# Graph aggregation layer, then masked multi-head attention, both with layer normalisation

A Trainium2 kernel in Tile, and a series of changes to it. Each change is traced through the code, then its result is given.

The fast path handles two batch elements per group: attention for group `g` is interleaved with the graph layer for group `g + 1`. Products with weight factors are built from F32R parts (a head, a low part and a difference), and weight factors stream through a ring of buffers in the FIFO order of `queue` and `coming`. TensorE multiplies into PSUM banks, ScalarE evicts, exponentiates and cuts heads, VectorE adds, transposes blocks and gathers statistics, and GpSimd subtracts low parts and multiplies by inverse denominators. Most instructions pass through `in_order`, which keeps program order on each engine, while Tile supplies semaphores and hands out the slots of each tag. A flag computed from the totals selects a general path when the unshifted softmax is not safe.

## The inputs

The reference program's inputs, by name, type and shape:

~~~text
x: float32 [64, 256, 512]
adj: int32 [256, 256]
L0_gnn_W: float32 [512, 1024]
L0_gnn_b: float32 [512]
L1_gnn_Wq: float32 [512, 512]
L1_gnn_bq: float32 [512]
L1_gnn_Wk: float32 [512, 512]
L1_gnn_bk: float32 [512]
L1_gnn_Wv: float32 [512, 512]
L1_gnn_bv: float32 [512]
L1_gnn_Wo: float32 [512, 512]
L1_gnn_bo: float32 [512]
~~~

## The kernel

This version passes the check below. Parts that the changes do not touch are left out, as marked.

~~~python
from contextlib import ExitStack
import concourse.bass as bass
import concourse.tile as tile
from concourse import mybir
from concourse.masks import make_identity
from concourse._compat import with_exitstack
F32 = mybir.dt.float32
F32R = mybir.dt.float32r
I32 = mybir.dt.int32
AF = mybir.ActivationFunctionType
ALU = mybir.AluOpType
AX = mybir.AxisListType
PSUM = bass.MemoryType.PSUM
P = 128
EPS = 1e-5
MASK = -3e38
LIMIT = 1e25
def load_weights(nc, pool, w, name):
    t = pool.tile([P, w.shape[0] // P, w.shape[1]], F32, tag=name, name=name)
    nc.scalar.dma_start(out=t, in_=w.rearrange("(c p) o -> p c o", p=P))
    return t
def transposed_graph(nc, a, aT, ident, pool, tag="tr"):
    NT = a.shape[1]
    for jc in range(NT):
        pt = pool.tile([P, 512], F32, tag=tag, name="pt_a")
# ... lines 26 to 28 left out
def layernorm(nc, small, mhalf, t):
    st = small.tile([P, 6], F32, tag="st", name="st")
    nc.vector.bn_stats(st, t)
    mv = small.tile([P, 2], F32, tag="mv", name="mv")
    nc.vector.bn_aggr(mv, st)
    ve = small.tile([P, 1], F32, tag="ve", name="ve")
    nc.vector.tensor_scalar(ve, mv[:, 1:2], EPS, None, ALU.add)
    rstd = small.tile([P, 1], F32, tag="rstd", name="rstd")
    nc.gpsimd.tensor_tensor(rstd, ve, mhalf, ALU.pow)
    nc.vector.tensor_scalar(t, t, mv[:, 0:1], rstd, ALU.subtract, ALU.mult)
def general_path(tc, x, adj, wiT, wjT, b0, wqT, bq, wkT, bk, wvT, bv, woT, bo, out):
    nc = tc.nc
    B, N, D = x.shape
    NT, NC, DH = N // P, D // P, 64
    with ExitStack() as ctx:
        const = ctx.enter_context(tc.tile_pool(name="g_const", bufs=1))
        work = ctx.enter_context(tc.tile_pool(name="g_work", bufs=1))
        small = ctx.enter_context(tc.tile_pool(name="g_small", bufs=2))
        psum = ctx.enter_context(tc.tile_pool(name="g_psum", bufs=2, space=PSUM))
        ident = const.tile([P, P], F32, name="g_ident")
        make_identity(nc, ident)
        mhalf = const.tile([P, 1], F32, name="g_mhalf")
# ... lines 51 to 55 left out
        for n, b in (("b0", b0), ("bv", bv), ("bo", bo)):
            bias[n] = const.tile([P, D], F32, name="g_" + n)
            nc.sync.dma_start(out=bias[n], in_=b.to_broadcast([P, D]))
        for n, b in (("bq", bq), ("bk", bk)):
            bias[n] = const.tile([P, NC], F32, name="g_" + n)
            nc.sync.dma_start(out=bias[n], in_=b)
        adj_i = const.tile([P, NT, N], I32, name="g_adj")
        nc.sync.dma_start(out=adj_i, in_=adj.rearrange("(t p) j -> p t j", p=P))
        a = const.tile([P, NT, N], F32, name="g_a")
        nc.vector.tensor_copy(a, adj_i)
        aT = const.tile([P, NT, N], F32, name="g_aT")
        transposed_graph(nc, a, aT, ident, psum)
        deg = const.tile([P, NT], F32, name="g_deg")
        nc.vector.tensor_reduce(deg, a, AX.X, ALU.add)
        maskb = const.tile([P, NT, N], F32, name="g_maskb")
        nc.vector.tensor_scalar(maskb, a, 0.0, MASK, ALU.is_equal, ALU.mult)
        with tc.For_i(0, B, 1) as i:
            xb = work.tile([P, NT, D], F32, tag="x", name="g_x")
            nc.sync.dma_start(out=xb, in_=x[bass.ds(i, 1)].rearrange("b (t p) d -> p (b t) d", p=P))
            xd = work.tile([P, NT, D], F32, tag="xd", name="g_xd")
            for t in range(NT):
                nc.vector.tensor_scalar(xd[:, t, :], xb[:, t, :], deg[:, t:t + 1], None, ALU.mult)
            def transposed(src, name):
                dst = work.tile([P, NC, N], F32, tag=name, name=name)
                for c in range(NC):
                    pt = psum.tile([P, 512], F32, tag="tr", name="g_pt")
                    for t in range(NT):
                        nc.tensor.transpose(pt[:, t * P:(t + 1) * P], src[:, t, c * P:(c + 1) * P], ident)
                    nc.scalar.copy(dst[:, c, :], pt[:, :N])
                return dst
            xdT = transposed(xd, "g_xdT")
            axT = work.tile([P, NC, N], F32, tag="axT", name="g_axT")
            for c in range(NC):
                pa = psum.tile([P, 512], F32, tag="mm", name="g_pa")
# ... lines 90 to 93 left out
            h = work.tile([P, NT, D], F32, tag="h", name="g_h")
            for t in range(NT):
                ts = slice(t * P, (t + 1) * P)
                po = psum.tile([P, 512], F32, tag="mm", name="g_po")
# ... lines 98 to 106 left out
            qT = work.tile([P, NC, N], F32, tag="qT", name="g_qT")
            kT = work.tile([P, NC, N], F32, tag="kT", name="g_kT")
            for dst, w, b in ((qT, wq_sb, bias["bq"]), (kT, wk_sb, bias["bk"])):
                for oc in range(NC):
                    pq = psum.tile([P, 512], F32, tag="mm", name="g_pq")
# ... lines 112 to 115 left out
            v = work.tile([P, NT, D], F32, tag="v", name="g_v")
            for t in range(NT):
                pv = psum.tile([P, 512], F32, tag="mm", name="g_pv")
# ... lines 119 to 122 left out
            aoT = work.tile([P, NC, N], F32, tag="aoT", name="g_aoT")
            for hd in range(2 * NC):
                pr, j = divmod(hd, 2)
                rows = slice(j * DH, (j + 1) * DH)
                ps = psum.tile([P, NT, N], F32, tag="sc", name="g_ps")
# ... lines 128 to 130 left out
                pe = work.tile([P, NT, N], F32, tag="pe", name="g_pe")
                nc.vector.scalar_tensor_tensor(pe, ps, 0.125, maskb, ALU.mult, ALU.add)
                nmax = small.tile([P, NT], F32, tag="nmax", name="g_nmax")
                nc.vector.tensor_reduce(nmax, pe, AX.X, ALU.max, negate=True)
                nc.vector.tensor_scalar(nmax, nmax, -MASK / 3, None, ALU.min)
                sums = small.tile([P, NT], F32, tag="sums", name="g_sums")
# ... lines 137 to 139 left out
                rs = small.tile([P, NT], F32, tag="rs", name="g_rs")
# ... lines 141 to 143 left out
                pT = work.tile([P, NT, N], F32, tag="pT", name="g_pT")
                for kc in range(NT):
                    pt = psum.tile([P, 512], F32, tag="tr", name="g_pt")
# ... lines 147 to 149 left out
                pav = psum.tile([P, 512], F32, tag="mm", name="g_pav")
# ... lines 151 to 154 left out
            for t in range(NT):
                po = psum.tile([P, 512], F32, tag="mm", name="g_po")
# ... lines 157 to 161 left out
                nc.vector.tensor_add(o, po, o)
                layernorm(nc, small, mhalf, o)
            nc.sync.dma_start(out=out[bass.ds(i, 1)].rearrange("b (t p) d -> p (b t) d", p=P), in_=h)
@with_exitstack
def gnn_then_attention_kernel(
    ctx: ExitStack,
    tc: tile.TileContext,
    x: bass.AP,
# ... lines 170 to 182 left out
):
    nc = tc.nc
    keep = ctx.enter_context(tc.tile_pool(name="keep", bufs=1))
    flag = keep.tile([P, 1], I32, name="flag")
# ... lines 187 to 191 left out
def unshifted_path(ctx, tc, flag, x, adj, wiT, wjT, b0, wqT, bq, wkT, bk, wvT, bv, woT, bo, out):
    nc = tc.nc
    B, N, D = x.shape
    NT = N // P
    NC = D // P
    DH = 64
    R = 32
    NB = 2
    NG = B // NB
    H = D // 2
    SLOTS = NB * NC // 2
    QSCALE = 0.125
    RING = 6
    UP, DOWN, LIFT = 1 + 2.0 ** -12, 1 - 2.0 ** -13, 2.0 ** 12
    assert NT == 2 and NC == 4
    const = ctx.enter_context(tc.tile_pool(name="const", bufs=1))
    p1 = ctx.enter_context(tc.tile_pool(name="p1", bufs=1))
    p2 = ctx.enter_context(tc.tile_pool(name="p2", bufs=2))
    p3 = ctx.enter_context(tc.tile_pool(name="p3", bufs=3))
    p5 = ctx.enter_context(tc.tile_pool(name="p5", bufs=5))
    stream = ctx.enter_context(tc.tile_pool(name="stream", bufs=RING))
    small = ctx.enter_context(tc.tile_pool(name="small", bufs=4))
    dram = ctx.enter_context(tc.tile_pool(name="dram", bufs=1, space=bass.MemoryType.DRAM))
    ps_s = ctx.enter_context(tc.tile_pool(name="ps_s", bufs=2, space=PSUM))
    ps_v = ctx.enter_context(tc.tile_pool(name="ps_v", bufs=1, space=PSUM))
    ps_m = ctx.enter_context(tc.tile_pool(name="ps_m", bufs=3, space=PSUM))
    def bank(name):
        return ps_m.tile([P, 512], F32, tag="mm", name=name)
    def score_banks(name):
        return ps_s.tile([P, 2, 512], F32, tag="sc", name=name)
    def score_bank(name):
        return score_banks(name)[:, 0, :]
    def value_bank(name):
        return ps_v.tile([P, 512], F32, tag="av", name=name)
    def in_order(ins):
        tc.keep_in_program_order(ins)
    def anywhere(ins):
        pass
    def matmul(*args, **kw):
        in_order(nc.tensor.matmul(*args, **kw))
    def transpose(*args):
        in_order(nc.tensor.transpose(*args))
    xh = {}
    def load_x(b):
        if b < B:
            xh[b] = p5.tile([P, NT, D], F32, tag="xh", name="xh")
            in_order(nc.sync.dma_start(out=xh[b], in_=x[b].rearrange("(t p) d -> p t d", p=P)))
    b_bc = p1.tile([P, D], F32, tag="spread", name="b_bc")
    xB, hB = {}, {}
    def load_xB(b):
        if b < B:
            xB[b] = p1.tile([P, N // R, P], F32, tag="xB", name="xB")
            for q in range(D // P):
                in_order(nc.sync.dma_start(out=xB[b][q * R:(q + 1) * R],
                                           in_=x[b][:, q * P:(q + 1) * P].rearrange("(r a) n -> r a n", r=R)))
    load_xB(0)
    factors = []
    raw_j = [p2.tile([P, 2, D], F32, tag="xhead", name="raw") for _ in range(2)]
    raw_i = [p1.tile([P, 2, D], F32, tag=t, name="raw") for t in ("xdiff", f"wj{NC - 1}")]
    adj_i = p2.tile([P, NT, N], I32, tag="pe", name="adj_i")
    for w, raw in ((wjT, raw_j), (wiT, raw_i)):
        for h in range(2):
            in_order(nc.sync.dma_start(out=raw[h], in_=w.rearrange("(p h c) o -> p h c o", h=2, c=2)[:, h]))
    xT, xP, hP, qT, kT, vv, aoT, aoP = ({} for _ in range(8))
    ident = p1.tile([P, P], F32, tag="unused", name="ident")
    make_identity(nc, ident)
    mhalf = const.tile([P, 1], F32, name="mhalf")
    nc.gpsimd.memset(mhalf, -0.5)
    ones = const.tile([P, P], F32, name="ones")
    nc.gpsimd.memset(ones, 1.0)
    rtot = const.tile([P, B, NC // 2], F32, name="rtot")
    etot = const.tile([P, B, NC], F32, name="etot")
    graph = const.tile([P, NT, N], F32R, name="graph")
    maskT = const.tile([P, NT, N], F32, name="maskT")
    degb = const.tile([P, NT, D], F32, name="degb")
    a = p2.tile([P, NT, N], F32, tag="pe", name="a")
    aT = p2.tile([P, NT, N], F32, tag="pk", name="aT")
    deg = const.tile([P, NT], F32, tag="deg", name="deg")
    deg_up = const.tile([P, NT], F32, tag="deg_up", name="deg_up")
    def degrees():
        in_order(nc.vector.tensor_copy(a, adj_i))
        in_order(nc.vector.tensor_reduce(deg, a, AX.X, ALU.add))
        in_order(nc.vector.tensor_scalar(deg_up, deg, UP, None, ALU.mult))
    def turn_graph():
        both = score_banks("pt_a")
        for t in range(NT):
            for i in range(NT):
                transpose(both[:, t, i * P:(i + 1) * P], a[:, i, t * P:(t + 1) * P], ident)
        in_order(nc.scalar.copy(graph, both[:, :, :N]))
        in_order(nc.scalar.copy(aT, both[:, :, :N]))
    inexact = const.tile([P, 1], F32, name="inexact")
    def check_graph():
        exact = p2.tile([P, NT, N], F32, tag="hF", name="exact")
# ... lines 285 to 287 left out
    def degree_bias():
        for t in range(NT):
            in_order(nc.scalar.activation(degb[:, t, :], b_bc, AF.Identity, scale=deg[:, t:t + 1]))
    def add_bias(b):
        in_order(nc.gpsimd.tensor_tensor(xh[b], xh[b], degb, ALU.add))
    def load_bias(b, name):
        t = const.tile([P, NC], F32, tag=name, name=name)
        in_order(nc.sync.dma_start(out=t, in_=b))
        return t
    def channels(q):
        half, j = divmod(q, 2)
        return slice(j * DH + half * R, j * DH + (half + 1) * R)
    def chunk_sets(q, n=NC):
        if q < 2:
            return [(slice(0, n), slice(0, n))]
        return [(slice(i, n, 2), slice(1 - i, n, 2)) for i in range(2)]
# ... lines 304 to 321 left out
    bv_t = const.tile([P, NC], F32, tag="bvt", name="bv_t")
    bo_bc = const.tile([P, D], F32, name="bo_bc")
    weights = {"wq": wqT, "wk": wkT, "wv": wvT, "wo": woT}
    kept = {name: dram.tile([NC, P, 3, D], F32, tag=name, name=name) for name in (*weights, "wi")}
# ... lines 326 to 335 left out
    def raw_tile(tag):
        return [p1.tile([P, NC, D], F32, tag=tag, name="raw")]
# ... lines 338 to 342 left out
    def spread_value_bias():
        spread = bias["wide"] = p1.tile([P, NC, P], F32, tag="spread", name="spread")
        in_order(nc.vector.tensor_copy(spread, bv_t.unsqueeze(2).to_broadcast([P, NC, P])))
# ... lines 346 to 349 left out
    def bring(several=1, left=1):
        for _ in range(several):
            if queue:
                name, j, first = queue.pop(0)
                f = stream.tile([P, 3, D], F32R, tag="factor", name="factor")
                coming.append(f)
                if first:
                    begin_make(f, name, j)
                    end_makes(left)
                else:
                    end_makes()
                    in_order(nc.scalar.dma_start(out=f.bitcast(F32), in_=kept[name][j]))
    def cut(f):
        return [f[:, i, :].rearrange("p (c o) -> p c o", c=NC) for i in range(3)]
    def begin_make(f, name, j):
        head, lift, diff = cut(f)
        low = lows.pop() if lows else p2.tile([P, NC, P], F32, tag="hF", name="low")
        for cs, raw in pieces(name, j):
            in_order(nc.scalar.activation(head[:, cs], raw, AF.Identity, scale=DOWN))
        for cs, raw in pieces(name, j):
            in_order(nc.gpsimd.tensor_tensor(low[:, cs], raw, head[:, cs].bitcast(F32), ALU.subtract))
        started.append((f, low, name, j))
    def end_makes(left=0):
        while len(started) > left:
            f, low, name, j = started.pop(0)
            head, lift, diff = cut(f)
            in_order(nc.scalar.activation(lift, low, AF.Identity, scale=LIFT))
            in_order(nc.vector.scalar_tensor_tensor(diff, low, LIFT, head.bitcast(F32), ALU.mult, ALU.subtract))
            if name != "wj":
                in_order(nc.sync.dma_start(out=kept[name][j], in_=f.bitcast(F32)))
    def make_first(name, j):
        f = p1.tile([P, 3, D], F32R, tag=f"wj{j if name == 'wj' else j % 2}", name="factor")
        if name == "wj":
            factors.append(f)
        begin_make(f, name, j)
        end_makes(1)
    def fold_value_bias():
        pb = bank("pb")
        for c in range(NC):
            matmul(pb, bias["wide"][:, c], raws["wo"][c][:, 0, :], start=(c == 0), stop=(c == NC - 1))
        in_order(nc.vector.tensor_add(bo_bc, pb, bo_bc))
    def norm_stats(t, order=anywhere):
        st = small.tile([P, 6], F32, tag="st", name="st")
        order(nc.vector.bn_stats(st, t))
        mv = small.tile([P, 2], F32, tag="mv", name="mv")
        order(nc.vector.bn_aggr(mv, st))
        ve = small.tile([P, 1], F32, tag="ve", name="ve")
        order(nc.vector.tensor_scalar(ve, mv[:, 1:2], EPS, None, ALU.add))
        below = small.tile([P, 1], F32, tag="below", name="below")
        order(nc.vector.tensor_scalar(below, mv[:, 0:1], -1.0, None, ALU.mult))
        rstd = small.tile([P, 1], F32, tag="rstd", name="rstd")
        order(nc.gpsimd.tensor_tensor(rstd, ve, mhalf, ALU.pow))
        return below, rstd
    def norm_apply(t, below, rstd, order=anywhere):
        shift = small.tile([P, 1], F32, tag="shift", name="shift")
        order(nc.scalar.activation(shift, below, AF.Identity, scale=rstd))
        order(nc.scalar.activation(t, t, AF.Identity, bias=shift, scale=rstd))
    def norm(t, order=anywhere):
        norm_apply(t, *norm_stats(t, order), order)
    def transposed(dst, blocks):
        in_order(nc.vector.transpose(dst.rearrange("p c (n a) -> p a c n", n=R),
                                     blocks.rearrange("p a (r c) -> p a c r", c=NC)))
    def turn_x(b, tag="xT"):
        if b < B:
            xT[b] = p1.tile([P, NC, N], F32, tag=tag, name="xT")
            transposed(xT[b], xB.pop(b))
    def x_head(b):
        if b < B:
            xP[b] = [p2.tile([P, NC, N], F32R, tag="xhead", name="x_head"), None, None]
            split_head(xP[b], xT[b])
    def x_diff(b):
        if b < B:
            xP[b][2] = p1.tile([P, NC, N], F32R, tag="hD" if b % NB else "xdiff", name="x_diff")
            split_diff(xP[b], xT[b])
    def x_low(b):
        if b < B:
            xP[b][1] = p1.tile([P, NC, N], F32R, tag="hL" if b % NB else "xlow", name="x_low")
            split_low(xP[b], xT[b], nc.gpsimd)
    def x_least(b):
        if b < B:
            xP[b][2] = p1.tile([P, NC, N], F32R, tag="xdiff", name="x_diff")
            in_order(nc.scalar.activation(xP[b][2], xP[b][0].bitcast(F32), AF.Identity, scale=UP - 1))
    def x_less_low(b):
        if b < B:
            d = xP[b][2]
            in_order(nc.gpsimd.tensor_tensor(d, d.bitcast(F32), xP[b][1].bitcast(F32), ALU.subtract))
    class Layer0:
        def __init__(self, b, plain=False):
            self.b, self.plain, self.streamed = b, plain, None
            self.banks, self.stats, self.mj, self.hi, self.lo = {}, {}, {}, {}, {}
        def times(self, side, t, which=(0, 1, 2), kind="M"):
            raw, parts = (raw_j, factors) if side == "j" else (raw_i, self.streamed)
            if which[0] == 0:
                self.banks[side, t] = (bank("po"), None) if self.plain else pair(kind)
            X, Y = self.banks[side, t]
            if self.plain:
                for c in ((0, 1), (2,), (3,))[which[0]] if len(which) == 1 else range(NC):
                    matmul(X, xT[self.b][:, c, t * P:(t + 1) * P], raw[c // 2][:, c % 2, :], start=(c == 0),
                           stop=(c == NC - 1))
                return
            for n in which:
                for c in range(NC):
                    rows_of_product((X, Y), xP[self.b], t, parts[c], c, (n,))
        def graph_half(self, t, which=(0, 1, 2)):
            self.times("j", t, which)
        def take_x(self, t):
            m = self.mj[t] = p3.tile([P, D], F32, tag="mj", name="mj")
            in_order(nc.scalar.activation(m, self.banks["j", t][0], AF.Identity, scale=1.0 if self.plain else UP))
        def take_y(self, t):
            if not self.plain:
                in_order(nc.vector.tensor_add(self.mj[t], self.banks["j", t][1], self.mj[t]))
        def take(self, t):
            self.take_x(t)
            self.take_y(t)
        def cut_up(self, t):
            m = self.mj.pop(t)
            self.hi[t] = p2.tile([P, D], F32R, tag="hi", name="hi")
            self.lo[t] = p3.tile([P, D], F32R, tag="mj", name="lo")
            in_order(nc.scalar.copy(self.hi[t], m))
            in_order(nc.vector.tensor_tensor(self.lo[t], m, self.hi[t].bitcast(F32), ALU.subtract))
        def own_half(self, t, which=(0, 1, 2), kind="M"):
            self.times("i", t, which if len(which) == 1 else (0, 2, 1), kind)
            if len(which) > 1 or which[0] == 2:
                self.add_own(t)
# ... lines 474 to 478 left out
        def neighbours(self):
            self.pa = score_banks("pa")
            for n, (part, j) in enumerate((part, j) for part in (self.hi, self.lo) for j in (1, 0)):
                for i in (1, 0):
                    matmul(self.pa[:, i, :], graph[:, j, i * P:(i + 1) * P], part[j],
                           start=(n == 0), stop=(n == 2 * NT - 1))
        def add(self, t):
            r = xh[self.b][:, t, :]
            in_order(nc.vector.tensor_add(r, self.pa[:, t, :], r))
        def stat(self, t):
            self.stats[t] = norm_stats(xh[self.b][:, t, :], in_order)
        def give(self, t):
            norm_apply(xh[self.b][:, t, :], *self.stats[t], in_order)
    def direct_steps(b):
        k = {}
        stats = {}
        def left(t, h):
            return xT[b][:, 2 * h:2 * h + 2, t * P:(t + 1) * P]
        def graph_half(h):
            if h == 0:
                k["mj"] = score_banks("po")
            for t in (1, 0):
                for c in range(2):
                    matmul(k["mj"][:, t, :], left(t, h)[:, c, :], raw_j[h][:, c, :],
                           start=(h == 0 and c == 0), stop=(h == 1 and c == 1))
        def own_half(t):
            k["mi", t] = bank("po")
            for h in range(2):
                for c in range(2):
                    matmul(k["mi", t], left(t, h)[:, c, :], raw_i[h][:, c, :], start=(h == 0 and c == 0),
                           stop=(h == 1 and c == 1))
        def halves(t):
            if t == 1:
                k["hi"] = {i: p2.tile([P, D], F32R, tag="hi", name="hi") for i in (1, 0)}
                k["lo"] = {i: p3.tile([P, D], F32R, tag="mj", name="lo") for i in (1, 0)}
            in_order(nc.scalar.copy(k["hi"][t], k["mj"][:, t, :]))
            in_order(nc.vector.tensor_tensor(k["lo"][t], k["mj"][:, t, :], k["hi"][t].bitcast(F32), ALU.subtract))
        def add_own(t):
            r = xh[b][:, t, :]
            in_order(nc.vector.scalar_tensor_tensor(r, k["mi", t], deg[:, t:t + 1], r, ALU.mult, ALU.add))
        def neighbours():
            k["pa"] = score_banks("pa")
            for n, (part, j) in enumerate((part, j) for part in ("hi", "lo") for j in (1, 0)):
                for i in (1, 0):
                    matmul(k["pa"][:, i, :], graph[:, j, i * P:(i + 1) * P], k[part][j],
                           start=(n == 0), stop=(n == 2 * NT - 1))
        def add(t):
            r = xh[b][:, t, :]
            in_order(nc.vector.tensor_add(r, k["pa"][:, t, :], r))
        def stat(t):
            stats[t] = norm_stats(xh[b][:, t, :], in_order)
        def give(t):
            norm_apply(xh[b][:, t, :], *stats[t], in_order)
        return graph_half, own_half, halves, add_own, neighbours, add, stat, give
    def three(tags):
        return [p1.tile([P, NC, NB * N], F32R, tag=t, name=t) for t in tags]
    def new_h(g):
        hP[g] = three(("hA", "hL", "hD"))
    def split_head(parts, src):
        in_order(nc.scalar.activation(parts[0], src, AF.Identity, scale=DOWN))
    def split_diff(parts, src):
        in_order(nc.vector.scalar_tensor_tensor(parts[2], parts[0].bitcast(F32), UP, src, ALU.mult, ALU.subtract))
    def split_low(parts, src, engine):
        in_order(engine.tensor_tensor(parts[1], src, parts[0].bitcast(F32), ALU.subtract))
    def split_three(parts, src, engine):
        split_head(parts, src)
        split_diff(parts, src)
        split_low(parts, src, engine)
    def cut_parts(parts, cs, cols):
        return [m if m is None else m[:, cs, cols] for m in parts]
    h_cols = {}
    def send_h(b, t):
        i = b % NB
        if t == 1:
            h_cols[b] = dram.tile([NT, D // P, P, P], F32, tag=f"h{i}", name="h_cols")
        in_order(nc.sync.dma_start(out=h_cols[b][t].rearrange("q p n -> p q n"),
                                   in_=xh[b][:, t, :].rearrange("p (q n) -> p q n", n=P)))
    def fetch_h(b, t):
        hB[b, t] = p1.tile([P, P // R, P], F32, tag=f"hB{t}", name="hB")
        in_order(nc.sync.dma_start(out=hB[b, t].rearrange("p a n -> p (a n)"),
                                   in_=h_cols[b][t].rearrange("q (r a) n -> (q r) (a n)", r=R)))
    def turn_h(b, t):
        g, i = divmod(b, NB)
        if i == 0 and t == 1:
            new_h(g)
        hF = p2.tile([P, NC, P], F32, tag="hF", name="hF")
        transposed(hF, hB.pop((b, t)))
        cols = slice(i * N + t * P, i * N + (t + 1) * P)
        return cut_parts(hP[g], slice(0, NC), cols), hF
    def h_transpose(b, t):
        g, i = divmod(b, NB)
        if i == 0 and t == 1:
            new_h(g)
        pt = bank("pt_h").rearrange("p (c n) -> p c n", c=NC)
        for c in range(NC):
            transpose(pt[:, c, :], xh[b][:, t, :].rearrange("p (n c) -> p c n", c=NC)[:, c, :], ident)
        cols = slice(i * N + t * P, i * N + (t + 1) * P)
        split_three(cut_parts(hP[g], slice(0, NC), cols), pt, nc.vector)
    def add_output_bias(b):
        in_order(nc.gpsimd.tensor_tensor(xh[b], xh[b], bo_bc.unsqueeze(1).to_broadcast([P, NT, D]), ALU.add))
# ... lines 579 to 583 left out
    def rows_of_product(banks, parts, t, f, c, which=(0, 1, 2)):
        X, Y = banks
# ... lines 586 to 594 left out
    def cols_product(banks, parts, f):
        X, Y = banks
# ... lines 597 to 604 left out
    def qk_step(g, store, tag, bias, m, kind):
        def run():
            if m == 0:
                store[g] = p1.tile([P, NC, NB * N], F32, tag=tag, name=tag)
            X, Y = banks = pair(kind)
            cols_product(banks, hP[g], coming.pop(0))
            dst = store[g][:, m, :]
            in_order(nc.scalar.activation(dst, X, AF.Identity, bias=bias[:, m:m + 1], scale=UP))
            in_order(nc.vector.tensor_add(dst, Y, dst))
            bring()
        return run
    def v_evict(g, i, t, banks):
        X, Y = banks
# ... lines 618 to 620 left out
    def v_step(g, i, t, kind, last):
        def run():
            if g not in vv:
                vv[g] = p1.tile([P, NB, NT, D], F32, tag="v", name="v_sb")
            banks = pair(kind)
            for c in range(NC):
                rows_of_product(banks, hP[g], NT * i + t, coming[0 if last else c], c)
                if last:
                    coming.pop(0)
                    if c == 1:
                        bring(2, 9)
            v_evict(g, i, t, banks)
            if last:
                bring(2)
        return run
    def v_pair(g, i, kinds, last):
        def run():
            if g not in vv:
                vv[g] = p1.tile([P, NB, NT, D], F32, tag="v", name="v_sb")
            banks = {t: pair(kinds[t]) for t in (1, 0)}
            if last:
                for t in (1, 0):
                    for c in range(NC):
                        rows_of_product(banks[t], hP[g], NT * i + t, coming[0 if t == 0 else c], c)
                        if t == 0:
                            coming.pop(0)
                            bring()
                    v_evict(g, i, t, banks[t])
            else:
                for c in range(NC):
                    for t in (1, 0):
                        rows_of_product(banks[t], hP[g], NT * i + t, coming[c], c)
                for t in (1, 0):
                    v_evict(g, i, t, banks[t])
        return run
    def o_steps(g, early, turn):
        banks = {}
        r = {n: xh[NB * g + n // NT][:, n % NT, :] for n in range(NB * NT)}
        def times(n, cs, which):
            for c in cs:
                rows_of_product(banks[n], early if n < NT and c < 2 else aoP[g], n, coming[c], c, which)
        def add_x(n):
            in_order(nc.vector.scalar_tensor_tensor(r[n], banks[n][0], UP, r[n], ALU.mult, ALU.add))
        def add_y(n):
            in_order(nc.vector.tensor_add(r[n], banks[n][1], r[n]))
        def begin():
            banks[0] = pair("M")
            times(0, (0, 1), (0, 1, 2))
        def go_on():
            times(0, (2, 3), (0, 1))
        def own():
            banks[1] = pair("S")
            times(1, (0, 1), (0, 1, 2))
            times(0, (2, 3), (2,))
            times(1, (2, 3), (0, 1))
            times(1, (2, 3), (2,))
        def adds(n):
            add_x(n)
            add_y(n)
# ... lines 680 to 702 left out
        def take(i):
            for b, t in rows[i:i + NT]:
                stats[b, t] = norm_stats(xh[b][:, t, :], in_order)
# ... lines 706 to 711 left out
    def scores(g, w):
        i, pr = divmod(w, NC)
        n0 = i * N
        ps = score_banks("ps").rearrange("p j (t q) -> p j t q", t=NT)
        for kc in range(NT):
            for j in range(2):
                rows = slice(j * DH, (j + 1) * DH)
                matmul(ps[:, j, kc, :], kT[g][rows, pr, n0 + kc * P:n0 + (kc + 1) * P],
                       qT[g][rows, pr, n0:n0 + N], start=True, stop=True)
        def exponentials(pair_up=True):
            pe = p2.tile([P, 2, NT, N], F32, tag="pe", name="pe")
            in_order(nc.vector.tensor_add(
                pe.rearrange("p j t q -> p j (t q)"), ps.rearrange("p j t q -> p j (t q)"),
                maskT.rearrange("p t q -> p (t q)").unsqueeze(1).to_broadcast([P, 2, NT * N])))
            flat = pe.rearrange("p j t q -> p (j t q)")
            in_order(nc.scalar.activation(flat, flat, AF.Exp, scale=QSCALE,
                                          accum_out=etot[:, NB * g + i, pr:pr + 1]))
            made[g, w] = pe, p2.tile([P, 2, N], F32, tag="pk", name="pk")
            if pair_up:
                add_pairs(g, w)
        return exponentials
    def add_pairs(g, w):
        pe, pk = made[g, w]
        in_order(nc.gpsimd.tensor_tensor(pk, pe[:, :, 0, :], pe[:, :, 1, :], ALU.add))
# ... lines 736 to 738 left out
    def target(g, w):
        i, pr = divmod(w, NC)
        return aoT[g][:, pr // 2 * 2:pr // 2 * 2 + 2, i * N:(i + 1) * N]
    def values(g, w):
        i, pr = divmod(w, NC)
        if w == 0:
            aoT[g] = p1.tile([P, NC, NB * N], F32, tag="aoT", name="aoT")
        pp = w % 2
        if pp == 0:
            pavs[g] = value_bank("pav").rearrange("p (r q) -> p r q", r=2)
        pe, _ = made[g, w]
        for kc in range(NT):
            for q in range(P // R):
                d0 = 2 * pr * DH + channels(q).start
                matmul(pavs[g][q * R:(q + 1) * R, pp ^ (q // 2), :], vv[g][:, i, kc, d0:d0 + R], pe[:, q % 2, kc, :],
                       start=(kc == 0), stop=(kc == NT - 1), tile_position=(0, q * R))
    def multiply():
        while products:
            d, spread = products.pop()
            in_order(nc.gpsimd.tensor_tensor(d, d, spread, ALU.mult))
    def divide_two(g, w, apart=False):
        dst = target(g, w)
        last = w == NB * NC - 1 and g < NG - 1
        in_order(nc.scalar.copy(dst, pavs[g]))
        i, pr = divmod(w, NC)
        end = divide(dst, [made.pop((g, w - 1))[1], made.pop((g, w))[1]],
                     rtot[:, NB * g + i, pr // 2:pr // 2 + 1], last, last or g == NG - 1 and w == 3)
        return end if apart else end()
    def total(rden, total_out):
        unused = p1.tile([P, N], F32, tag="unused", name="unused")
        in_order(nc.scalar.activation(unused, rden, AF.Identity, accum_out=total_out))
    def divide_at_once(g, w):
# ... lines 771 to 776 left out
        inverses = p1.tile([P, 2, N], F32, tag="spread", name="rden")
# ... lines 778 to 781 left out
    def end_values(inverses):
        unused = p2.tile([P, 2, N], F32, tag="hi", name="unused")
        in_order(nc.scalar.activation(unused, inverses, AF.Identity, accum_out=rtot[:, B - 1, NC // 2 - 1:NC // 2]))
    def ao_parts(g, i, cs):
        cols = slice(i * N, (i + 1) * N)
        return cut_parts(aoP[g], cs, cols), aoT[g][:, cs, cols]
    def cut_early(g):
        both = p1.tile([P, 2, 2, N], F32R, tag="xlow", name="early")
        low = p1.tile([P, 2, N], F32R, tag="xdiff", name="early")
        return [both[:, 0], low, both[:, 1]], aoT[g][:, 0:2, :N]
    def divide(dst, pks, total_out, last, other):
        den = bank("den")[:, :N]
        for pp in range(2):
            for j in range(2):
                q = 2 * pp + j
                matmul(den[q * R:(q + 1) * R, :], ones[:, :R], pks[pp][:, j, :], start=True, stop=True,
                       tile_position=(0, q * R))
        def end():
            spread = (p3 if other else p1).tile([P, 2, N], F32, tag="mj" if other else "spread", name="spread")
            rden = spread[:, 0, :]
            in_order(nc.vector.reciprocal(rden, den))
            for half in range(2):
                issuer = nc.scalar if last and half else nc.sync
                in_order(issuer.dma_start(out=spread[half * DH:(half + 1) * DH, 1, :],
                                          in_=spread[(1 - half) * DH:(2 - half) * DH, 0, :]))
            products.append((dst, spread))
            if last:
                return lambda: total(rden, total_out)
            total(rden, total_out)
        return end
    def run(steps):
        for s in steps:
            s()
    def product_order():
        return [("wv", c) for c in range(NC)] + [(n, m) for m in range(NC) for n in ("wq", "wk")]
    queue.extend([(*p, True) for p in product_order() + [("wo", c) for c in range(NC)]])
    for g in range(NG - 1):
        if g:
            queue.extend([(n, c, False) for n in ("wi", "wo") for c in range(NC)])
        queue.extend([(*p, False) for p in product_order()])
    def projection_steps(g, kinds="", paired=True):
        if paired:
            v = [v_pair(g, 0, "MS", False), v_pair(g, 1, "AS", True)]
        else:
            v = [v_step(g, i, t, kinds[NT * i + t], (i, t) == (NB - 1, 0)) for i in range(NB) for t in range(NT)]
        q, k = ([qk_step(g, store, tag, bias, m, kinds[m]) for m in range(NC)]
                for store, tag, bias, kinds in ((qT, "qT", bq_sb, "SSSM"), (kT, "kT", bk_sb, "MMMA")))
# ... lines 829 to 835 left out
    load_x(0)
    load_xB(1)
    load_x(1)
    load_raw("wv", raw_tile("v"))
    load_xB(2)
    load_raw("wq", raw_tile("aoT"))
    load_raw("wk", [p5.tile([P, NT, D], F32, tag="xh", name="raw") for _ in range(2)])
# ... lines 843 to 846 left out
    spare_lows = p1.tile([P, NC, NC, P], F32, tag="qT", name="lows")
# ... lines 848 to 856 left out
    add_bias(0)
    add_bias(1)
    turn_x(1, "kT")
    own0(1)
# ... lines 861 to 870 left out
    mj1(1)
    bring(3, 9)
    turn_x(2, "xT")
    load_xB(3)
    halves1(1)
    halves1(0)
    bring(1, 9)
    mi1(1)
    own1(1)
# ... lines 880 to 884 left out
    load_raw("wo", [p.tile([P, 1, D], F32, tag=t, name="raw") for p, t in ((p2, "hi"), (p3, "mj")) for _ in range(2)])
    end_makes()
    add_bias(2)
    v, q_, k = projection_steps(0, "SMSM", False)
    first, second = Layer0(2, True), Layer0(3, True)
    add1(1)
    stat1(1)
# ... lines 892 to 900 left out
    h_transpose(1, 0)
    first.own_half(1, (2,))
    run(v[3:4])
    bring(2)
    end_makes()
    run(v[2:3])
    for m in range(NC):
# ... lines 908 to 916 left out
    for g in range(NG - 1):
        b1, b2, b3 = NB * (g + 1), NB * (g + 1) + 1, NB * (g + 2)
        every, upper, lower = slice(0, NC), slice(0, 2), slice(2, NC)
        load_x(b3)
        load_xB(b3)
        if g == 0:
            fold_value_bias()
            add_output_bias(0)
            add_output_bias(1)
            add_bias(b2)
            for c in range(NC - 1):
                make_first("wi", c)
            first.graph_half(1)
            first.take(1)
            first.cut_up(1)
            first.graph_half(0)
            first.take(0)
            first.own_half(0)
            first.cut_up(0)
            make_first("wi", NC - 1)
            end_makes()
        else:
            first.streamed = second.streamed = coming[1:1 + NC]
            k[NC - 1]()
            x_low(b2)
            first.graph_half(0, (0, 2, 1))
            first.take(0)
            x_diff(b2)
            first.own_half(1, kind="S")
            first.own_half(0, kind="S")
            first.cut_up(0)
        values(g, 0)
        values(g, 1)
        divide_two(g, 1)
        run([scores(g, 2), scores(g, 3)])
        second.own_half(1)
        second.own_half(0)
        if g:
            for _ in range(NC):
                coming.pop(0)
                bring()
        values(g, 2)
        values(g, 3)
        multiply()
        early = cut_early(g)
        split_head(*early)
        divide_two(g, 3)
        now, later = scores(g, 4), scores(g, 5)
        now()
        second.graph_half(1, (0, 2, 1))
        second.take_x(1)
        later()
        second.take_y(1)
        split_diff(*early)
        split_low(*early, nc.gpsimd)
        first.neighbours()
        second.graph_half(0, (0, 2, 1))
        second.cut_up(1)
        first.add(1)
        first.add(0)
        second.take(0)
        first.stat(1)
        second.cut_up(0)
        first.give(1)
        send_h(b1, 1)
        values(g, 4)
        values(g, 5)
# ... lines 984 to 988 left out
        aoP[g] = three(("qT", "kT"))
        aoP[g].insert(1, None)
        begin, go_on, own, adds, others = o_steps(g, early[0], lambda t: turn_h(b2, t))
        begin()
        second.neighbours()
        split_head(*ao_parts(g, 0, lower))
        invert()
        split_diff(*ao_parts(g, 0, lower))
        first.stat(0)
        first.give(0)
        fetch_h(b1, 1)
        send_h(b1, 0)
        second.add(1)
        second.add(0)
        values(g, 6)
        values(g, 7)
        aoP[g][1], = three(("v",))
        split_low(*ao_parts(g, 0, lower), nc.gpsimd)
        go_on()
        multiply()
        total_up = divide_two(g, 7)
        own()
        split_head(*ao_parts(g, 1, upper))
        fetch_h(b1, 0)
        second.stat(1)
        second.give(1)
        h11 = turn_h(b1, 1)
        split_head(*h11)
        split_diff(*ao_parts(g, 1, upper))
        split_low(*ao_parts(g, 1, upper), nc.gpsimd)
        multiply()
        send_h(b2, 1)
        second.stat(0)
        second.give(0)
        adds(0)
        h10 = turn_h(b1, 0)
        split_head(*ao_parts(g, 1, lower))
        split_head(*h10)
        split_diff(*ao_parts(g, 1, lower))
        split_low(*ao_parts(g, 1, lower), nc.gpsimd)
        fetch_h(b2, 1)
        split_low(*h11, nc.gpsimd)
        split_diff(*h11)
        split_diff(*h10)
        split_low(*h10, nc.vector)
        send_h(b2, 0)
        adds(1)
        total_up()
        fetch_h(b2, 0)
        if g == 0:
            for c in range(NC):
                make_first("wj", c)
            end_makes()
        first, second = Layer0(b3) if b3 < B else None, Layer0(b3 + 1)
        v, q_, k = projection_steps(g + 1)
        end = finish_steps(g)
        others()
        turn_x(b3)
        load_xB(b3 + 1)
        v[0]()
        x_head(b3)
        x_low(b3)
        v[1]()
        x_diff(b3)
        run([end[0], q_[0], end[1], k[0], end[2], q_[1]])
        turn_x(b3 + 1)
        if first:
            first.graph_half(1, (0, 2, 1))
            first.take(1)
        run([end[3], k[1]])
        load_x(b3 + 1)
        add_output_bias(b1)
        if g + 2 < NG:
            add_bias(b3)
        run([q_[2]])
        add_output_bias(b2)
        x_head(b3 + 1)
        if first:
            first.cut_up(1)
        run([k[2], q_[3]])
        if g + 2 < NG:
            add_bias(b3 + 1)
        run([scores(g + 1, 0), scores(g + 1, 1)])
        if g + 2 == NG:
            k[3]()
    g = NG - 1
    wo_sb = p1.tile([P, NC, D], F32, tag="hA", name="wo_sb")
# ... lines 1076 to 1083 left out
    def finish(i, t):
        b = NB * g + i
        r = xh[b][:, t, :]
        nc.vector.tensor_add(r, outs[i, t], r)
        norm(r)
        nc.sync.dma_start(out=out[b].rearrange("(t p) d -> p t d", p=P)[:, t, :], in_=r)
    last = NB * NC - 1
    for w in range(last + 1):
        values(g, w)
# ... lines 1093 to 1109 left out
    rhi = const.tile([P, 1], F32, tag="rhi", name="rhi")
    nc.vector.tensor_reduce(rhi, rtot.rearrange("p b c -> p (b c)"), AX.X, ALU.add)
    ehi = const.tile([P, 1], F32, tag="ehi", name="ehi")
    nc.vector.tensor_reduce(ehi, etot.rearrange("p b c -> p (b c)"), AX.X, ALU.add)
    nc.vector.tensor_scalar(rhi, rhi, LIMIT, None, ALU.is_le)
    good = const.tile([P, 1], F32, tag="good", name="good")
# ... lines 1116 to 1120 left out
def kernel(x, adj, L0_gnn_W, L0_gnn_b, L1_gnn_Wq, L1_gnn_bq, L1_gnn_Wk, L1_gnn_bk,
# ... lines 1122 to 1127 left out
    D = x.shape[-1]
    W = np.asarray(L0_gnn_W)
# ... lines 1130 to 1146 left out
    for name, a in ins.items():
        arrays[f"in_{name}_dram"] = a
        args.append(nc.dram_tensor(f"in_{name}_dram", a.shape, mybir.dt.from_np(a.dtype), kind="ExternalInput").ap())
    args.append(nc.dram_tensor("out_dram", x.shape, F32, kind="ExternalOutput").ap())
# ... lines 1151 to 1155 left out
~~~

## The check

Each version is built for the chip and then run in the instruction-level simulator with its race detector on. The run must end, and the outputs must be finite and agree with the reference within bounds. A version can fail by a data race (a PSUM bank conflict among them), a semaphore race, a deadlock, NaN or inf, wrong values, a read of memory that it has not written, or a refusal by the build. The simulator fills memory that was never written with NaN and refuses most reads of bytes that still belong to an earlier tile. Tile gives a tile its slot at its first write; tiles of one tag take their slots in the order in which the code first writes them, while other ready work may be reordered; a deadlock over slots is found when the kernel is built.

## Change 1, to the kernel above

This one passes the check and is taken as given; some later changes start from it.

~~~diff
--- before.py
+++ after.py
@@ -201,7 +201,7 @@
     H = D // 2
     SLOTS = NB * NC // 2
     QSCALE = 0.125
-    RING = 6
+    RING = 7
     UP, DOWN, LIFT = 1 + 2.0 ** -12, 1 - 2.0 ** -13, 2.0 ** 12
     assert NT == 2 and NC == 4
     const = ctx.enter_context(tc.tile_pool(name="const", bufs=1))
@@ -210,7 +210,8 @@
     p3 = ctx.enter_context(tc.tile_pool(name="p3", bufs=3))
     p5 = ctx.enter_context(tc.tile_pool(name="p5", bufs=5))
     stream = ctx.enter_context(tc.tile_pool(name="stream", bufs=RING))
-    small = ctx.enter_context(tc.tile_pool(name="small", bufs=4))
+    small = ctx.enter_context(tc.tile_pool(name="small", bufs=3))
+    brief = ctx.enter_context(tc.tile_pool(name="brief", bufs=2))
     dram = ctx.enter_context(tc.tile_pool(name="dram", bufs=1, space=bass.MemoryType.DRAM))
     ps_s = ctx.enter_context(tc.tile_pool(name="ps_s", bufs=2, space=PSUM))
     ps_v = ctx.enter_context(tc.tile_pool(name="ps_v", bufs=1, space=PSUM))
@@ -246,7 +247,7 @@
                                            in_=x[b][:, q * P:(q + 1) * P].rearrange("(r a) n -> r a n", r=R)))
     load_xB(0)
     factors = []
-    raw_j = [p2.tile([P, 2, D], F32, tag="xhead", name="raw") for _ in range(2)]
+    raw_j = [p1.tile([P, 2, D], F32, tag=t, name="raw") for t in ("xhead", "xlow")]
     raw_i = [p1.tile([P, 2, D], F32, tag=t, name="raw") for t in ("xdiff", f"wj{NC - 1}")]
     adj_i = p2.tile([P, NT, N], I32, tag="pe", name="adj_i")
     for w, raw in ((wjT, raw_j), (wiT, raw_i)):
@@ -389,11 +390,11 @@
             matmul(pb, bias["wide"][:, c], raws["wo"][c][:, 0, :], start=(c == 0), stop=(c == NC - 1))
         in_order(nc.vector.tensor_add(bo_bc, pb, bo_bc))
     def norm_stats(t, order=anywhere):
-        st = small.tile([P, 6], F32, tag="st", name="st")
+        st = brief.tile([P, 6], F32, tag="st", name="st")
         order(nc.vector.bn_stats(st, t))
-        mv = small.tile([P, 2], F32, tag="mv", name="mv")
+        mv = brief.tile([P, 2], F32, tag="mv", name="mv")
         order(nc.vector.bn_aggr(mv, st))
-        ve = small.tile([P, 1], F32, tag="ve", name="ve")
+        ve = brief.tile([P, 1], F32, tag="ve", name="ve")
         order(nc.vector.tensor_scalar(ve, mv[:, 1:2], EPS, None, ALU.add))
         below = small.tile([P, 1], F32, tag="below", name="below")
         order(nc.vector.tensor_scalar(below, mv[:, 0:1], -1.0, None, ALU.mult))
@@ -415,7 +416,7 @@
             transposed(xT[b], xB.pop(b))
     def x_head(b):
         if b < B:
-            xP[b] = [p2.tile([P, NC, N], F32R, tag="xhead", name="x_head"), None, None]
+            xP[b] = [p1.tile([P, NC, N], F32R, tag="hA" if b % NB else "xhead", name="x_head"), None, None]
             split_head(xP[b], xT[b])
     def x_diff(b):
         if b < B:
@@ -786,8 +787,8 @@
         cols = slice(i * N, (i + 1) * N)
         return cut_parts(aoP[g], cs, cols), aoT[g][:, cs, cols]
     def cut_early(g):
-        both = p1.tile([P, 2, 2, N], F32R, tag="xlow", name="early")
-        low = p1.tile([P, 2, N], F32R, tag="xdiff", name="early")
+        both = p1.tile([P, 2, 2, N], F32R, tag="xlow" if g else "hL", name="early")
+        low = p1.tile([P, 2, N], F32R, tag="xdiff" if g else "hD", name="early")
         return [both[:, 0], low, both[:, 1]], aoT[g][:, 0:2, :N]
     def divide(dst, pks, total_out, last, other):
         den = bank("den")[:, :N]
@@ -901,7 +902,7 @@
     h_transpose(1, 0)
     first.own_half(1, (2,))
     run(v[3:4])
-    bring(2)
+    bring(3)
     end_makes()
     run(v[2:3])
     for m in range(NC):
@@ -938,6 +939,7 @@
         else:
             first.streamed = second.streamed = coming[1:1 + NC]
             k[NC - 1]()
+            x_head(b2)
             x_low(b2)
             first.graph_half(0, (0, 2, 1))
             first.take(0)
@@ -998,41 +1000,41 @@
         first.give(0)
         fetch_h(b1, 1)
         send_h(b1, 0)
-        second.add(1)
-        second.add(0)
         values(g, 6)
         values(g, 7)
         aoP[g][1], = three(("v",))
-        split_low(*ao_parts(g, 0, lower), nc.gpsimd)
+        split_low(*ao_parts(g, 0, lower), nc.vector)
         go_on()
+        second.add(1)
+        second.add(0)
         multiply()
         total_up = divide_two(g, 7)
         own()
         split_head(*ao_parts(g, 1, upper))
+        split_diff(*ao_parts(g, 1, upper))
+        split_low(*ao_parts(g, 1, upper), nc.gpsimd)
         fetch_h(b1, 0)
         second.stat(1)
         second.give(1)
         h11 = turn_h(b1, 1)
         split_head(*h11)
-        split_diff(*ao_parts(g, 1, upper))
-        split_low(*ao_parts(g, 1, upper), nc.gpsimd)
         multiply()
         send_h(b2, 1)
+        adds(0)
         second.stat(0)
-        second.give(0)
-        adds(0)
-        h10 = turn_h(b1, 0)
         split_head(*ao_parts(g, 1, lower))
-        split_head(*h10)
         split_diff(*ao_parts(g, 1, lower))
         split_low(*ao_parts(g, 1, lower), nc.gpsimd)
+        second.give(0)
         fetch_h(b2, 1)
+        adds(1)
+        h10 = turn_h(b1, 0)
+        split_head(*h10)
         split_low(*h11, nc.gpsimd)
         split_diff(*h11)
         split_diff(*h10)
         split_low(*h10, nc.vector)
         send_h(b2, 0)
-        adds(1)
         total_up()
         fetch_h(b2, 0)
         if g == 0:
@@ -1062,7 +1064,6 @@
             add_bias(b3)
         run([q_[2]])
         add_output_bias(b2)
-        x_head(b3 + 1)
         if first:
             first.cut_up(1)
         run([k[2], q_[3]])
~~~

## Change 2, on top of change 1

~~~diff
--- before.py
+++ after.py
@@ -1021,19 +1021,19 @@
         multiply()
         send_h(b2, 1)
         adds(0)
-        second.stat(0)
         split_head(*ao_parts(g, 1, lower))
         split_diff(*ao_parts(g, 1, lower))
-        split_low(*ao_parts(g, 1, lower), nc.gpsimd)
+        split_low(*ao_parts(g, 1, lower), nc.vector)
+        second.stat(0)
         second.give(0)
         fetch_h(b2, 1)
+        split_low(*h11, nc.gpsimd)
+        split_diff(*h11)
         adds(1)
         h10 = turn_h(b1, 0)
         split_head(*h10)
-        split_low(*h11, nc.gpsimd)
-        split_diff(*h11)
         split_diff(*h10)
-        split_low(*h10, nc.vector)
+        split_low(*h10, nc.gpsimd)
         send_h(b2, 0)
         total_up()
         fetch_h(b2, 0)
~~~

The change reorders the statistics, splits and additions near the loop's end and swaps the engines of two `split_low` calls. Two things are to be checked: whether the `hF` tiles of `h11` and `h10` have all their reads issued before their slots are needed again, and whether the early parts in `hL` and `hD` are fully read before the splits of `h11` write there.

The `hF` tag has two buffers. `h11 = turn_h(b1, 1)` fills one, and its readers are `split_head(*h11)` on ScalarE, `split_low(*h11, nc.gpsimd)` and `split_diff(*h11)` on VectorE. All three now stand before `h10 = turn_h(b1, 0)`, which can take the other buffer. The three splits of `h10` are issued before `send_h(b2, 0)`. The next users of the tag are the `low` tiles of `make_first("wj", c)` and, through the lambda given to `o_steps`, `turn_h(b2, t)`. They follow all six reads, so each slot is freed by work already queued.

`cut_early` places the early parts in `hL` and `hD` at `g == 0`. They serve rows `n < NT` and chunks `c < 2`: `begin()` issues `times(0, (0, 1), (0, 1, 2))` and `own()` issues `times(1, (0, 1), (0, 1, 2))`. `own()` precedes `turn_h(b1, 1)`, and its matmuls use nothing from `h11`. The splits of `h11` can wait for that slot without a circle. For later `g` those tags held `xP[b2]`, last read in `second.graph_half(0, (0, 2, 1))`.

Verdict: it passes the check.

Result: the version passed the check.

## Change 3, on top of change 1

~~~diff
--- before.py
+++ after.py
@@ -787,8 +787,8 @@
         cols = slice(i * N, (i + 1) * N)
         return cut_parts(aoP[g], cs, cols), aoT[g][:, cs, cols]
     def cut_early(g):
-        both = p1.tile([P, 2, 2, N], F32R, tag="xlow" if g else "hL", name="early")
-        low = p1.tile([P, 2, N], F32R, tag="xdiff" if g else "hD", name="early")
+        both = p1.tile([P, 2, 2, N], F32R, tag="xlow", name="early")
+        low = p1.tile([P, 2, N], F32R, tag="xdiff", name="early")
         return [both[:, 0], low, both[:, 1]], aoT[g][:, 0:2, :N]
     def divide(dst, pks, total_out, last, other):
         den = bank("den")[:, :N]
@@ -902,7 +902,7 @@
     h_transpose(1, 0)
     first.own_half(1, (2,))
     run(v[3:4])
-    bring(3)
+    bring(2)
     end_makes()
     run(v[2:3])
     for m in range(NC):
@@ -1011,11 +1011,11 @@
         total_up = divide_two(g, 7)
         own()
         split_head(*ao_parts(g, 1, upper))
-        split_diff(*ao_parts(g, 1, upper))
-        split_low(*ao_parts(g, 1, upper), nc.gpsimd)
         fetch_h(b1, 0)
         second.stat(1)
         second.give(1)
+        split_diff(*ao_parts(g, 1, upper))
+        split_low(*ao_parts(g, 1, upper), nc.gpsimd)
         h11 = turn_h(b1, 1)
         split_head(*h11)
         multiply()
~~~

The change makes `cut_early` use `xlow` and `xdiff` for every `g`, brings two factors instead of three before the loop, and moves two upper splits after `second.give(1)`. Two things are to be checked: whether `raw_j[1]` in `xlow` has had its last read issued before `split_head(*early)` writes that slot, and whether `coming` holds the expected factor at every pop.

`raw_j[1]` holds half of `wjT` in `xlow`, a tag with one `p1` buffer. With the new tags, `split_head(*early)` at `g == 0` writes `both[:, 0]` in that slot. Reads of `raw_j[1]` still follow: `second` is plain, so its two `graph_half` calls multiply by `raw[c // 2]`, and in the tail `make_first("wj", c)` cuts the `wj` factors from `wjT`, which the loads place in `raw_j`.

The cut begins with `nc.scalar.activation(head[:, cs], raw, AF.Identity, scale=DOWN)` on ScalarE, where `split_head` also runs. `in_order` keeps the cut behind `split_head(*early)`. `split_head` waits for `xlow`, `xlow` is released only after the cuts, and the cuts stand behind `split_head` in the same queue. The circle closes on one buffer, so the build cannot order the kernel.

`bring` moves entries from the head of `queue` to the tail of `coming`. The printed calls before the loop add 3 + 1 + 2 = 6, and `qk_step` pops one and brings one. The deepest index, in `coming[1:1 + NC]`, is 4, so this place is sound.

Verdict: it deadlocks.

Result: the version deadlocked.

~~~text
DeadlockException: Deadlock detected!
Tile early_909 (needed by I-911, InstActivation from kernel.py::539) is waiting for a slot of tag 'xlow' of pool 'p1' (bufs=1); all of that tag's slots are held by raw_101.
If the tiles on a line above must be live at the same time, raise bufs= for their tag or give some of them another tag.
  line 1152, in kernel: with tile_.TileContext(nc) as tc:
~~~

## Change 4, to the kernel above

~~~diff
--- before.py
+++ after.py
@@ -929,16 +929,19 @@
             first.graph_half(1)
             first.take(1)
             first.cut_up(1)
+            make_first("wi", 0)
             first.graph_half(0)
             first.take(0)
+            first.cut_up(0)
+            make_first("wi", 1)
             first.own_half(0)
-            first.cut_up(0)
-            make_first("wi", NC - 1)
             end_makes()
         else:
             first.streamed = second.streamed = coming[1:1 + NC]
             k[NC - 1]()
+            x_head(b2)
             x_low(b2)
+            add_bias(b2)
             first.graph_half(0, (0, 2, 1))
             first.take(0)
             x_diff(b2)
~~~

The change calls `make_first` for `"wi"` chunks 0 and 1 instead of chunk `NC - 1`, and adds `x_head(b2)` and `add_bias(b2)` to the later iterations. Two things are to be checked: whether the `make_first` calls fill every `kept["wi"]` block without needing a `wj` slot still pending in `started`, and whether `xh[b2]` receives `degb` exactly once.

The loop `for c in range(NC - 1)` still makes chunks 0, 1 and 2 in `wj0`, `wj1` and `wj0`. Each `end_makes(1)` leaves the newest entry, so chunk 2 stays in `started` and holds `wj0`, which has one buffer. The added `make_first("wi", 0)` asks for `wj0` again. Its head activation on ScalarE waits for chunk 2's release, which needs chunk 2's `lift`. `lift` is issued by the `end_makes(1)` after this `begin_make`, and `in_order` queues it on ScalarE behind the waiting head. The circle is closed.

`first.take(0)` is stuck on ScalarE behind it, and `first.cut_up(0)` holds up VectorE. The `po` banks of `first.graph_half(0)` and `first.own_half(0)` and the `den` bank of `divide_two(g, 1)` keep all three `ps_m` buffers, so `second.own_half(1)` finds no bank.

Two further faults lie behind this. Chunk 3 lost its call, so `kept["wi"][3]` is never filled. For `g > 0` the previous tail's `add_bias(b3 + 1)` already served this `b2`, so `degb` would be added twice. Both would need a kernel that builds, and the slot circle stops it first.

Verdict: it deadlocks.

Result: the version deadlocked.

~~~text
DeadlockException: Deadlock detected!
Tile factor_799 (needed by I-801, InstActivation from kernel.py::368) is waiting for a slot of tag 'wj0' of pool 'p1' (bufs=1); all of that tag's slots are held by factor_781.
Tile po_883 (needed by I-884, InstMatmult from kernel.py::231) is waiting for a slot of tag 'mm' of pool 'ps_m' (bufs=3); all of that tag's slots are held by den_852, po_806, po_824.
If the tiles on a line above must be live at the same time, raise bufs= for their tag or give some of them another tag.
  line 1154, in kernel: with tile_.TileContext(nc) as tc:
~~~

## Change 5, on top of change 1

~~~diff
--- before.py
+++ after.py
@@ -902,7 +902,7 @@
     h_transpose(1, 0)
     first.own_half(1, (2,))
     run(v[3:4])
-    bring(3)
+    bring(2)
     end_makes()
     run(v[2:3])
     for m in range(NC):
@@ -1000,22 +1000,22 @@
         first.give(0)
         fetch_h(b1, 1)
         send_h(b1, 0)
+        second.add(1)
+        second.add(0)
         values(g, 6)
         values(g, 7)
         aoP[g][1], = three(("v",))
-        split_low(*ao_parts(g, 0, lower), nc.vector)
+        split_low(*ao_parts(g, 0, lower), nc.gpsimd)
         go_on()
-        second.add(1)
-        second.add(0)
         multiply()
         total_up = divide_two(g, 7)
         own()
         split_head(*ao_parts(g, 1, upper))
-        split_diff(*ao_parts(g, 1, upper))
-        split_low(*ao_parts(g, 1, upper), nc.gpsimd)
         fetch_h(b1, 0)
         second.stat(1)
         second.give(1)
+        split_diff(*ao_parts(g, 1, upper))
+        split_low(*ao_parts(g, 1, upper), nc.gpsimd)
         h11 = turn_h(b1, 1)
         split_head(*h11)
         multiply()
~~~

The change brings two factors instead of three before the loop, moves `second.add` ahead of `values(g, 6)`, returns one `split_low` to `nc.gpsimd`, and places two upper splits after `second.give(1)`. Two things are to be checked: whether `coming` holds the expected factor at every use, and whether the `v` slot's last read by `values(g, 7)` can finish before the GpSimd `split_low` writes it.

`bring` takes entries from the head of `queue` and appends them to `coming`, so the order does not depend on how many are brought. The printed calls before the loop add 3 + 1 = 4, enough for `coming[c]` up to index 3 in `v[3]`, then 2 more. The last `v_step` pops four and brings four, and `qk_step` pops one and brings one. Six entries cover `coming[1:1 + NC]`, whose last index is 4, and fit a ring of seven.

The `v` tag has one buffer. `values(g, 7)` is the last reader of `vv[g]`, and the GpSimd `split_low(*ao_parts(g, 0, lower), nc.gpsimd)` first writes the new tile. `values` fetches `made[g, w]`, so the exponentials for blocks 6 and 7 are traced earlier. `begin()` and `second.neighbours()`, ahead on TensorE, use the early parts and `hi`/`lo` cuts, also issued earlier. TensorE reaches `values(g, 7)` without that subtraction, and `go_on()` comes after it.

`second.add` still runs once per row, after `second.neighbours()` and before `second.stat(1)`. The moved upper splits touch `aoT` and `aoP`, while `second.give(1)` writes `xh[b2]`.

Verdict: it passes the check.

Result: the version passed the check.
